# A change to a kernel

A Trainium2 kernel in Tile for eight cores. Each change is traced through the code before it is run; then its result is given, and at the end why.

## The inputs

From the reference program:

~~~python
kernel_name = 'mk_seq_postln_d1_jaxref_r4_c9b5e2'
~~~

The reference program's inputs, by name, type and shape, before any split over the cores:

~~~text
L0_attn_x: bfloat16 [8, 2048, 256]
L0_attn_Wq: bfloat16 [256, 256]
L0_attn_bq: bfloat16 [256]
L0_attn_Wk: bfloat16 [256, 256]
L0_attn_bk: bfloat16 [256]
L0_attn_Wv: bfloat16 [256, 256]
L0_attn_bv: bfloat16 [256]
L0_attn_Wo: bfloat16 [256, 256]
L0_attn_bo: bfloat16 [256]
L0_attn_rw: bfloat16 [16, 16, 64]
L0_ffn_Wg: bfloat16 [256, 1024]
L0_ffn_bg: bfloat16 [1024]
L0_ffn_Wu: bfloat16 [256, 1024]
L0_ffn_bu: bfloat16 [1024]
L0_ffn_Wd: bfloat16 [1024, 256]
L0_ffn_bd: bfloat16 [256]
L0_ffn_Wq: bfloat16 [256, 512]
L0_ffn_keys: bfloat16 [4, 64, 2, 64]
L0_ffn_down_embed: bfloat16 [1024, 256]
L0_ffn_up_embed: bfloat16 [1024, 256]
~~~

## The kernel

This version passes the check below.

~~~python
import concourse.bass as bass
import concourse.tile as tile
from concourse import mybir
from concourse.masks import make_identity
F32 = mybir.dt.float32
BF16 = mybir.dt.bfloat16
I32 = mybir.dt.int32
ALU = mybir.AluOpType
ACTF = mybir.ActivationFunctionType
AX = mybir.AxisListType
def input_shard_spec():
    return {"L0_attn_x": (("core_a", "core_b", "hbm"), None, None)}
def kernel(tc: tile.TileContext, ins: dict, outs: list) -> None:
    nc = tc.nc
    out = outs[0][:]
    x_in = ins["L0_attn_x"][:]
    A = lambda n: ins["L0_attn_" + n][:]
    Fi = lambda n: ins["L0_ffn_" + n][:]
    V, S, P, T = nc.vector, nc.scalar, nc.gpsimd, nc.tensor
    EPS = 1e-6
    LNEPS = 1e-5
    from contextlib import ExitStack
    with ExitStack() as st:
        pool = lambda name, bufs: st.enter_context(tc.sbuf_pool(name=name, bufs=bufs))
        psum = lambda name, bufs: st.enter_context(tc.psum_pool(name=name, bufs=bufs))
        cp = pool("const", 1)
        px = pool("px", 3)
        p2 = pool("p2", 2)
        pa_st = ExitStack()
        pa = pa_st.enter_context(tc.sbuf_pool(name="pa", bufs=1))
        pa3 = pa_st.enter_context(tc.sbuf_pool(name="pa3", bufs=3))
        ps_mm = psum("ps_mm", 4)
        ps_y = psum("ps_y", 1)
        ps_sm = psum("ps_sm", 2)
        ps_g = psum("ps_g", 1)
        MM = lambda: ps_mm.tile([128, 512], F32, name="mm", tag="mm")
        SM = lambda shape, dt, name: ps_sm.tile(shape, dt, name=name, tag="sm")
        Y2 = lambda: ps_y.tile([128, 512], F32, name="yy2", tag="yy2")
        warm = cp.tile([128, 1], F32, name="warm")
        P.memset(warm[:], 0.0)
        warm2 = cp.tile([128, 1], F32, name="warm2")
        S.activation(out=warm2[:], in_=warm[:], func=ACTF.Silu)
        wz = cp.tile([128, 128], BF16, name="wz")
        V.memset(wz[:], 0.0)
        wp_ = ps_y.tile([128, 512], F32, name="yy2", tag="yy2")
        for _ in range(22):
            T.matmul(wp_[:, 0:128], wz[:], wz[:], start=True, stop=True)
        x_sb = pa.tile([128, 16, 256], BF16, name="x_sb")
        xv = x_in[0].rearrange("(p t) d -> p t d", t=16)
        wk = cp.tile([128, 2, 256], BF16, name="wk")
        wv = cp.tile([128, 2, 256], BF16, name="wv")
        wq = cp.tile([128, 2, 256], BF16, name="wq")
        wo = cp.tile([128, 2, 256], BF16, name="wo")
        rwl = pa.tile([128, 2, 64], BF16, name="rwl")
        brow = cp.tile([128, 2, 256], BF16, name="brow")
        bcol_in = pa.tile([32, 128], BF16, name="bcol_in")
        bk_in = pa.tile([2, 128], BF16, name="bk_in")
        wg = cp.tile([128, 2, 1024], BF16, name="wg")
        wu = cp.tile([128, 2, 1024], BF16, name="wu")
        de = cp.tile([128, 8, 256], BF16, name="de")
        ue = cp.tile([128, 8, 256], BF16, name="ue")
        wd = cp.tile([128, 8, 256], BF16, name="wd")
        wfq = pa.tile([128, 2, 4, 2, 64], BF16, name="wfq")
        keys = pa.tile([128, 2, 128], BF16, name="keys")
        ident = cp.tile([128, 128], BF16, name="ident")
        make_identity(nc, ident[:])
        bvb = pa.tile([128, 256], BF16, name="bvb")
        cen = cp.tile([128, 2, 256], BF16, name="cen")
        P.memset(cen[:], -1.0 / 256)
        for dc in range(2):
            V.tensor_tensor(out=cen[:, dc, dc * 128:dc * 128 + 128], in0=cen[:, dc, dc * 128:dc * 128 + 128],
                            in1=ident[:], op=ALU.add)
        V.memset(brow[:], 0.0)
        w2 = lambda a: a.rearrange("(c p) e -> p c e", p=128)
        vec = lambda a: a.rearrange("(c p) -> c p", p=128)
        ld = nc.sync.dma_start
        ld2 = nc.scalar.dma_start
        ld(out=x_sb[:, 0:4, :], in_=xv[:, 0:4, :])
        ld2(out=wk[:], in_=w2(A("Wk")))
        ld(out=bk_in[:], in_=vec(A("bk")))
        ld2(out=bcol_in[16:18, :], in_=vec(A("bq")))
        ld(out=x_sb[:, 4:8, :], in_=xv[:, 4:8, :])
        ld2(out=rwl[:], in_=A("rw").rearrange("(c h) e f -> (h e) c f", c=2))
        ld(out=wv[:], in_=w2(A("Wv")))
        ld2(out=bcol_in[0:8, :], in_=vec(Fi("bg")))
        ld2(out=bcol_in[8:16, :], in_=vec(Fi("bu")))
        ld(out=x_sb[:, 8:12, :], in_=xv[:, 8:12, :])
        ld(out=wq[:], in_=w2(A("Wq")))
        ld(out=x_sb[:, 12:16, :], in_=xv[:, 12:16, :])
        ld(out=bvb[:], in_=A("bv").partition_broadcast(128))
        ld(out=wo[:], in_=w2(A("Wo")))
        ld(out=brow[0:1, 0, :], in_=A("bo").unsqueeze(0))
        ld(out=brow[0:1, 1, :], in_=Fi("bd").unsqueeze(0))
        ld(out=keys[:], in_=w2(Fi("keys").rearrange("h k p n -> (h k) (p n)")))
        for dc in range(2):
            src = Fi("Wq")[dc * 128:(dc + 1) * 128, :].rearrange("d (p h n) -> d p h n", p=2, h=4)
            for pp in range(2):
                ld(out=wfq[:, dc, :, pp, :], in_=src[:, pp])
        ld(out=de[:], in_=w2(Fi("down_embed")))
        ld(out=wg[:], in_=w2(Fi("Wg")))
        ld(out=wu[:], in_=w2(Fi("Wu")))
        ld(out=wd[:], in_=w2(Fi("Wd")))
        ld(out=ue[:], in_=w2(Fi("up_embed")))
        hm_i = cp.tile([128, 8], I32, name="hm_i")
        P.iota(hm_i[:], [[-16, 8]], base=0, channel_multiplier=1)
        hm1 = cp.tile([128, 8], BF16, name="hm1")
        hm = cp.tile([128, 8], BF16, name="hm")
        V.tensor_scalar(out=hm1[:], in0=hm_i[:], scalar1=0.0, scalar2=None, op0=ALU.is_ge)
        V.scalar_tensor_tensor(out=hm[:], in0=hm_i[:], scalar=15.0, in1=hm1[:], op0=ALU.is_le, op1=ALU.mult)
        rwb = cp.tile([128, 2, 8, 64], BF16, name="rwb")
        rwf = rwb[:].rearrange("p c h f -> p c (h f)")
        ones0 = cp.tile([128, 128], BF16, name="ones0")
        P.memset(ones0[:], 0.0)
        P.memset(ones0[0:1, :], 1.0)
        epsc = cp.tile([128, 128], BF16, name="epsc")
        P.memset(epsc[:], EPS)
        kvm = cp.tile([128, 8, 34], BF16, name="kvm")
        P.memset(kvm[:], 0.0)
        P.memset(kvm[0:64, :, 0:16], 1.0)
        P.memset(kvm[0:64, :, 32:33], 1.0)
        P.memset(kvm[64:128, :, 16:32], 1.0)
        P.memset(kvm[64:128, :, 33:34], 1.0)
        kio = cp.tile([128, 512], I32, name="kio")
        P.iota(kio[:], [[0, 8], [1, 64]], base=0, channel_multiplier=0)
        iotaJ = cp.tile([128, 128, 2], BF16, name="iotaJ")
        P.iota(iotaJ[:], [[1, 128], [0, 2]], base=0, channel_multiplier=0, allow_small_or_imprecise_dtypes=True)
        mhalf = cp.tile([128, 4], F32, name="mhalf")
        P.memset(mhalf[:], -0.5)
        iota8 = cp.tile([128, 8, 32], BF16, name="iota8")
        P.iota(iota8[:], [[1, 8], [0, 32]], base=0, channel_multiplier=0, allow_small_or_imprecise_dtypes=True)
        tokm = cp.tile([128, 4, 32], BF16, name="tokm")
        P.memset(tokm[:], 0.0)
        for q in range(4):
            P.memset(tokm[32 * q:32 * q + 32, q, :], 1.0)
        BG = lambda c: bcol[:, c:c + 1]
        BU = lambda c: bcol[:, 8 + c:9 + c]
        BQ = lambda m: bcol[:, 16 + m:17 + m]
        BK = lambda m: bkcol[:, m:m + 1]
        fold = pa.tile([128, 8, 128], F32, name="fold")
        def centre(w, n):
            h = 128
            P.tensor_tensor(out=fold[:, 0:n, 0:h], in0=w[:, :, 0:h], in1=w[:, :, h:2 * h], op=ALU.add)
            while h > 1:
                h //= 2
                P.tensor_tensor(out=fold[:, 0:n, 0:h], in0=fold[:, 0:n, 0:h], in1=fold[:, 0:n, h:2 * h], op=ALU.add)
            P.tensor_scalar(out=fold[:, 0:n, 0:1], in0=fold[:, 0:n, 0:1], scalar1=-1.0 / 256, scalar2=None, op0=ALU.mult)
            P.tensor_tensor(out=w[:], in0=w[:], in1=fold[:, 0:n, 0:1].to_broadcast([128, n, 256]), op=ALU.add)
        centre(wo, 2)
        centre(brow, 2)
        centre(wd, 8)
        centre(ue, 8)
        xT = cp.tile([128, 2, 2048], BF16, name="xT")
        vext = pa.tile([128, 16, 8, 34], BF16, name="vext")
        P.memset(vext[:, :, :, 32:34], 1.0)
        bcol = cp.tile([128, 18], F32, name="bcol")
        bkcol = cp.tile([128, 2], F32, name="bkcol")
        kvm2 = cp.tile([128, 8, 34], BF16, name="kvm2")
        P.memset(kvm2[:, :, 32:34], 0.0)
        epsn = cp.tile([128, 8, 2], BF16, name="epsn")
        P.memset(epsn[:], 1.0 / 128)
        kvx = ps_g.tile([128, 8, 34], F32, name="kvx", tag="g")
        deT = cp.tile([128, 2, 1024], BF16, name="deT")
        keyT = cp.tile([128, 2, 128], BF16, name="keyT")
        wfqT = cp.tile([128, 4, 256], BF16, name="wfqT")
        wsim = cp.tile([128, 2, 512], BF16, name="wsim")
        kvb = cp.tile([128, 8, 34], BF16, name="kvb")
        dp = st.enter_context(tc.tile_pool(name="land", bufs=1, space=bass.MemoryType.DRAM))
        every = [dp.tile([8, 128, 1024], BF16, name="every0"), dp.tile([8, 128, 512], BF16, name="every1")]
        lastland = [cp.tile([128, 8, 256], BF16, name="ll%d" % t) for t in range(4)]
        ET = mybir.EngineType
        qTs, qps = {}, {}
        def q_chunks(b, PS=None, dve=()):
            bs = slice(b * 512, b * 512 + 512)
            def qT_piece(m):
                if m == 0:
                    qTs[b] = p2.tile([128, 2, 512], BF16, name="qT")
                    qps[b] = p2.tile([128, 8, 512], BF16, name="qp")
                pp = (PS or MM)()
                for dc in range(2):
                    T.matmul(pp[:], wq[:, dc, m * 128:m * 128 + 128], xT[:, dc, bs], start=dc == 0, stop=dc == 1)
                S.activation(out=qTs[b][:, m, :], in_=pp[:], func=ACTF.Identity, bias=BQ(m), scale=1.0)
            def qp_piece(pr):
                m, r = pr // 4, pr % 4
                pp = (PS or MM)()
                T.matmul(pp[:], rwf[:, m, r * 128:r * 128 + 128], qTs[b][:, m, :], start=True, stop=True)
                if pr in dve:
                    V.tensor_scalar(out=qps[b][:, pr, :], in0=pp[:], scalar1=0.0, scalar2=None, op0=ALU.max)
                else:
                    S.activation(out=qps[b][:, pr, :], in_=pp[:], func=ACTF.Relu)
            return [lambda m=m: qT_piece(m) for m in range(2)] + [lambda p=p: qp_piece(p) for p in range(8)]
        def x_transpose(b):
            bs = slice(b * 512, b * 512 + 512)
            tp = SM([128, 2, 512], BF16, "tp")
            for t in range(4):
                for dc in range(2):
                    T.transpose(tp[:, dc, t * 128:t * 128 + 128], x_sb[:, 4 * b + t, dc * 128:dc * 128 + 128], ident[:])
            if b == 0:
                for dc in range(2):
                    V.tensor_copy(out=xT[:, dc, bs], in_=tp[:, dc])
            else:
                S.copy(out=xT[:, :, bs], in_=tp[:])
        kTs = {}
        def k_proj(b, m):
            bs = slice(b * 512, b * 512 + 512)
            if m == 0:
                kTs[b] = pa.tile([128, 2, 512], BF16, name="kT%d" % (b % 2))
            pp = MM()
            for dc in range(2):
                T.matmul(pp[:], wk[:, dc, m * 128:m * 128 + 128], xT[:, dc, bs], start=dc == 0, stop=dc == 1)
            S.activation(out=kTs[b][:, m, :], in_=pp[:], func=ACTF.Identity, bias=BK(m), scale=1.0)
        def v_pair(tt0):
            vp = Y2()
            for u in range(2):
                for dc in range(2):
                    T.matmul(vp[:, u * 256:u * 256 + 256], xT[:, dc, (tt0 + u) * 128:(tt0 + u) * 128 + 128], wv[:, dc, :],
                             start=dc == 0, stop=dc == 1)
            S.activation(out=vext[:, tt0:tt0 + 2, :, 0:32].rearrange("p t a b -> p (t a) b"),
                         in_=vp[:].rearrange("p (a b) -> p a b", b=32), func=ACTF.Copy)
        kpts = {}
        def k_feat(tt):
            b, t = tt // 4, tt % 4
            kpts[tt] = pa3.tile([128, 2, 4, 128], BF16, name="kpt")
            for m in range(2):
                pp = MM()
                T.matmul(pp[:], kTs[b][:, m, t * 128:t * 128 + 128], rwf[:, m, :], start=True, stop=True)
                V.tensor_scalar(out=kpts[tt][:, m].rearrange("p r f -> p (r f)"), in0=pp[:], scalar1=0.0, scalar2=EPS,
                                op0=ALU.max, op1=ALU.add)
        def kv_acc(tt):
            for pr in range(8):
                T.matmul(kvx[:, pr, :], kpts[tt][:, pr // 4, pr % 4, :], vext[:, tt, pr, :],
                         start=(tt == 0 and pr == 0), stop=tt == 15, skip_group_check=True)
        def wsim_part(dc, pp):
            wp = MM()
            for h in range(4):
                T.matmul(wp[:, h * 64:h * 64 + 64], wfqT[pp * 64:pp * 64 + 64, h, dc * 128:dc * 128 + 128],
                         keyT[pp * 64:pp * 64 + 64, h // 2, (h % 2) * 64:(h % 2) * 64 + 64], start=True, stop=True)
            (V.tensor_copy if dc else S.copy)(out=wsim[:, dc, pp * 256:pp * 256 + 256], in_=wp[:, 0:256])
        def deT_part(dc, half):
            tp = ps_mm.tile([128, 4, 128], BF16, name="tp2", tag="mm")
            for c in range(4):
                T.transpose(tp[:, c, :], de[:, half * 4 + c, dc * 128:dc * 128 + 128], ident[:])
            V.tensor_copy(out=deT[:, dc, half * 512:half * 512 + 512], in_=tp[:].rearrange("p a b -> p (a b)"))
        with tc.manual_schedule(engines={ET.PE, ET.Activation, ET.DVE}):
            x_transpose(0)
            bct = SM([128, 32], BF16, "bct")
            T.transpose(bct[:, 0:2], bk_in[:], ident[0:2, 0:2])
            V.tensor_copy(out=bkcol[:], in_=bct[:, 0:2])
            k_proj(0, 0)
            k_proj(0, 1)
            for c in range(2):
                V.tensor_tensor(out=rwb[:, c], in0=rwl[:, c].unsqueeze(1).to_broadcast([128, 8, 64]),
                                in1=hm[:].unsqueeze(2).to_broadcast([128, 8, 64]), op=ALU.mult)
            q0 = q_chunks(0, lambda: SM([128, 512], F32, "qps"))
            for tt in range(16):
                b = tt // 4
                if tt % 2 == 0:
                    v_pair(tt)
                if b < 3:
                    if tt % 4 == 1:
                        x_transpose(b + 1)
                    elif tt % 4 == 2:
                        k_proj(b + 1, 0)
                    elif tt % 4 == 3:
                        k_proj(b + 1, 1)
                    elif tt == 4:
                        bct = SM([128, 32], BF16, "bct")
                        T.transpose(bct[:, 0:18], bcol_in[0:18, :], ident[0:18, 0:18])
                        V.tensor_copy(out=bcol[:], in_=bct[:, 0:18])
                        q0.pop(0)()
                    elif tt == 8:
                        q0.pop(0)()
                else:
                    q0.pop(0)()
                k_feat(tt)
                if b == 3:
                    q0.pop(0)()
                if tt >= 2:
                    kv_acc(tt - 2)
            V.tensor_tensor(out=kvm2[:, :, 0:32], in0=bvb[:].rearrange("p (a b) -> p a b", b=32), in1=kvm[:, :, 0:32],
                            op=ALU.mult)
            kv_acc(14)
            tp = SM([128, 2, 128], BF16, "tp3")
            for c in range(2):
                T.transpose(tp[:, c, :], keys[:, c, :], ident[:])
            S.copy(out=keyT[:], in_=tp[:])
            kv_acc(15)
            t1 = pa.tile([128, 8, 34], F32, name="t1")
            V.tensor_tensor(out=t1[:], in0=kvm2[:], in1=kvx[:, :, 32:33].to_broadcast([128, 8, 34]), op=ALU.mult)
            kvf = pa.tile([128, 8, 34], F32, name="kvf")
            V.tensor_tensor(out=kvf[:], in0=kvx[:], in1=kvm[:], op=ALU.mult)
            V.tensor_tensor(out=kvb[:], in0=kvf[:], in1=t1[:], op=ALU.add)
            tp = SM([128, 4, 256], BF16, "tp4")
            for h in range(4):
                for dc in range(2):
                    T.transpose(tp[:, h, dc * 128:dc * 128 + 128], wfq[:, dc, h].rearrange("d p n -> d (p n)"), ident[:])
            S.copy(out=wfqT[:], in_=tp[:])
        pa_st.close()
        p3 = st.enter_context(tc.sbuf_pool(name="p3", bufs=3, reuse_waits="tile"))
        p4 = st.enter_context(tc.sbuf_pool(name="p4", bufs=4, reuse_waits="tile"))
        p5 = st.enter_context(tc.sbuf_pool(name="p5", bufs=2, reuse_waits="tile"))
        def ln_stats(yp):
            sq = p3.tile([128, 256], BF16, name="sq")
            ss = p3.tile([128, 1], F32, name="ss")
            S.activation(out=sq[:], in_=yp, func=ACTF.Square, accum_out=ss[:])
            rs = p3.tile([128, 1], F32, name="rs")
            P.tensor_scalar(out=rs[:], in0=ss[:], scalar1=1.0 / 256, scalar2=LNEPS, op0=ALU.mult, op1=ALU.add)
            P.tensor_tensor(out=rs[:], in0=rs[:], in1=mhalf[:, 0:1], op=ALU.pow)
            return rs[:]
        def ln_pair(b, ts):
            B = blk[b]
            mv = p3.tile([128, 2, 2], F32, name="mvp")
            for i, t in enumerate(ts):
                bst = p3.tile([128, 6], F32, name="bst")
                V.bn_stats(out=bst[:], in_=B.yp[t])
                V.bn_aggr(out=mv[:, i, :], in_=bst[:])
            rs = p3.tile([128, 2], F32, name="rsp")
            P.tensor_scalar(out=rs[:], in0=mv[:, :, 1], scalar1=LNEPS, scalar2=None, op0=ALU.add)
            P.tensor_tensor(out=rs[:], in0=rs[:], in1=mhalf[:, 0:2], op=ALU.pow)
            for i, t in enumerate(ts):
                B.ln[t] = rs[:, i:i + 1]
        class Blk:
            pass
        blk = [Blk() for _ in range(4)]
        def A1p(b, t):
            B = blk[b]
            if t == 0:
                B.ob = p2.tile([128, 4, 256], BF16, name="obf")
                B.oT = p2.tile([128, 2, 512], BF16, name="oT")
                B.x1 = p2.tile([128, 4, 256], BF16, name="x1")
                B.x1T = px.tile([128, 2, 512], BF16, name="x1T")
                B.tv = p2.tile([128, 2, 16, 8], F32, name="tv")
                B.yp, B.ln, B.at, B.sp = {}, {}, {}, {}
            qp = qps[b]
            if b == 0 and t >= 2:
                at = ps_mm.tile([128, 8, 34], F32, name="atm", tag="mm")
            else:
                at = SM([128, 8, 34], F32, "at")
            T.matmul(at[:], epsc[:], kvb[:], start=True, stop=False, skip_group_check=True)
            T.matmul(at[:, :, 32:34], epsc[:], epsn[:], start=False, stop=False, skip_group_check=True)
            for pr in range(8):
                T.matmul(at[:, pr, :], qp[:, pr, t * 128:t * 128 + 128], kvb[:, pr, :], start=False, stop=pr == 7,
                         skip_group_check=True)
            B.at[t] = at
        def A1v(b, t):
            B = blk[b]
            at = B.at[t]
            rn = p3.tile([128, 8, 2], F32, name="rn")
            V.reciprocal(out=rn[:], in_=at[:, :, 32:34])
            V.tensor_tensor(out=B.ob[:, t, :].rearrange("p (a h d) -> p a h d", a=8, h=2),
                            in0=at[:, :, 0:32].rearrange("p a (h d) -> p a h d", h=2),
                            in1=rn[:].unsqueeze(3).to_broadcast([128, 8, 2, 16]), op=ALU.mult)
        def A2(b, t):
            B = blk[b]
            tp = SM([128, 2, 128], BF16, "tpo")
            for dc in range(2):
                T.transpose(tp[:, dc, :], B.ob[:, t, dc * 128:dc * 128 + 128], ident[:])
            S.copy(out=B.oT[:, :, t * 128:t * 128 + 128], in_=tp[:])
        def A3p(b, t):
            B = blk[b]
            gs = slice(b * 512 + t * 128, b * 512 + t * 128 + 128)
            GB = lambda: ps_g.tile([128, 512], F32, name="gb", tag="g")
            YS = lambda: SM([128, 512], F32, "ys")
            yp = (MM if b else (Y2, GB, YS, YS)[t])()[:, 0:256]
            T.matmul(yp, ones0[:], brow[:, 0, :], start=True, stop=False)
            for dc in range(2):
                T.matmul(yp, xT[:, dc, gs], cen[:, dc, :], start=False, stop=False)
            for dc in range(2):
                T.matmul(yp, B.oT[:, dc, t * 128:t * 128 + 128], wo[:, dc, :], start=False, stop=dc == 1)
            B.yp[t] = yp
        def A3v(b, t):
            blk[b].ln[t] = ln_stats(blk[b].yp[t])
        def A3b(b, t):
            B = blk[b]
            rs = B.ln[t]
            S.activation(out=B.x1[:, t, :], in_=B.yp[t], func=ACTF.Copy, scale=rs)
        def A4(b, t):
            B = blk[b]
            if b == 0:
                tp = ps_mm.tile([128, 2, 128], BF16, name="tpm", tag="mm")
            else:
                tp = SM([128, 2, 128], BF16, "tpo")
            for dc in range(2):
                T.transpose(tp[:, dc, :], B.x1[:, t, dc * 128:dc * 128 + 128], ident[:])
            (V.tensor_copy if b == 1 else S.copy)(out=B.x1T[:, :, t * 128:t * 128 + 128], in_=tp[:])
        def A5p(b, t):
            B = blk[b]
            sp = SM([128, 512], F32, "sim")
            for dc in range(2):
                T.matmul(sp[:], B.x1T[:, dc, t * 128:t * 128 + 128], wsim[:, dc, :], start=dc == 0, stop=dc == 1)
            B.sp[t] = sp
        def A5v(b, t):
            B = blk[b]
            sp = B.sp[t]
            pk = p5.tile([128, 512], I32, name="pk")
            V.scalar_tensor_tensor(out=pk[:], in0=sp[:].bitcast(I32), scalar=-64, in1=kio[:],
                                   op0=ALU.bitwise_and, op1=ALU.bitwise_or)
            pkf = pk[:].bitcast(F32)
            for pp in range(2):
                for h in range(4):
                    V.max(out=B.tv[:, pp, t * 4 + h, :], in_=pkf[:, (pp * 4 + h) * 64:(pp * 4 + h) * 64 + 64])
        def A1(b, t):
            A1p(b, t)
            A1v(b, t)
        def A3(b, t):
            A3p(b, t)
            A3v(b, t)
        def A5(b, t):
            A5p(b, t)
            A5v(b, t)
        SEGS = [(0, 1, 8, 0), (1, 2, 4, 8), (2, 4, 2, 12), (4, 8, 1, 16)]
        def K1(b):
            B = blk[b]
            tv = B.tv
            ti = p2.tile([128, 2, 16, 8], I32, name="ti")
            V.tensor_scalar(out=ti[:], in0=tv[:].bitcast(I32), scalar1=63, scalar2=None, op0=ALU.bitwise_and)
            tx = p2.tile([128, 16, 8], I32, name="tx")
            V.tensor_scalar(out=tx[:], in0=ti[:, 0], scalar1=64, scalar2=1023, op0=ALU.mult, op1=ALU.min)
            B.cv = p2.tile([128, 16, 20], F32, name="cv")
            B.cj = p2.tile([128, 16, 20], I32, name="cj")
            for (a0, a1, nb, off) in SEGS:
                na = a1 - a0
                shp = [128, 16, na, nb]
                P.tensor_tensor(out=B.cv[:, :, off:off + na * nb].rearrange("p g (a b) -> p g a b", a=na),
                                in0=tv[:, 0, :, a0:a1].unsqueeze(3).to_broadcast(shp),
                                in1=tv[:, 1, :, 0:nb].unsqueeze(2).to_broadcast(shp), op=ALU.add)
                V.tensor_tensor(out=B.cj[:, :, off:off + na * nb].rearrange("p g (a b) -> p g a b", a=na),
                                in0=tx[:, :, a0:a1].unsqueeze(3).to_broadcast(shp),
                                in1=ti[:, 1, :, 0:nb].unsqueeze(2).to_broadcast(shp), op=ALU.bitwise_or)
        def K2(b):
            B = blk[b]
            cpk = p2.tile([128, 16, 20], I32, name="cpk")
            V.scalar_tensor_tensor(out=cpk[:], in0=B.cv[:].bitcast(I32), scalar=-1024, in1=B.cj[:],
                                   op0=ALU.bitwise_and, op1=ALU.bitwise_or)
            B.sel = p2.tile([128, 16, 8], F32, name="sel")
            for g in range(16):
                V.max(out=B.sel[:, g, :], in_=cpk[:, g, :].bitcast(F32))
            B.df = p2.tile([128, 16, 8], F32, name="df")
            V.tensor_tensor(out=B.df[:], in0=B.sel[:], in1=B.sel[:, :, 0:1].to_broadcast([128, 16, 8]), op=ALU.subtract)
        def K3(b):
            B = blk[b]
            si = B.sel[:].rearrange("p a b -> p (a b)").bitcast(I32)
            li = p2.tile([128, 128], I32, name="li")
            V.tensor_scalar(out=li[:], in0=si, scalar1=127, scalar2=None, op0=ALU.bitwise_and)
            hi = p2.tile([128, 128], I32, name="hi")
            V.tensor_scalar(out=hi[:], in0=si, scalar1=7, scalar2=7, op0=ALU.logical_shift_right, op1=ALU.bitwise_and)
            lb = p2.tile([128, 128], BF16, name="lb")
            P.tensor_copy(out=lb[:], in_=li[:])
            hb = p2.tile([128, 128], BF16, name="hb")
            P.tensor_copy(out=hb[:], in_=hi[:])
            B.lb, B.hb = lb, hb
        def K4(b):
            B = blk[b]
            lb, hb = B.lb, B.hb
            B.lT = p2.tile([128, 4, 32], BF16, name="lT")
            hT = p2.tile([128, 4, 32], BF16, name="hT")
            V.transpose(B.lT[:].rearrange("p a b -> p (a b)"), lb[:])
            V.transpose(hT[:].rearrange("p a b -> p (a b)"), hb[:])
            sm = p2.tile([128, 16], F32, name="smx")
            V.tensor_reduce(out=sm[:], in_=B.ex[:], axis=AX.X, op=ALU.add)
            rc = p2.tile([128, 16], F32, name="rc")
            V.reciprocal(out=rc[:], in_=sm[:])
            pb = p2.tile([128, 16, 8], BF16, name="pb")
            V.tensor_tensor(out=pb[:], in0=B.ex[:], in1=rc[:].unsqueeze(2).to_broadcast([128, 16, 8]), op=ALU.mult)
            pT = p2.tile([128, 4, 32], BF16, name="pT")
            V.transpose(pT[:].rearrange("p a b -> p (a b)"), pb[:].rearrange("p a b -> p (a b)"))
            B.X = p2.tile([128, 4, 8, 32], BF16, name="X")
            V.tensor_tensor(out=B.X[:], in0=hT[:].unsqueeze(2).to_broadcast([128, 4, 8, 32]),
                            in1=iota8[:].unsqueeze(1).to_broadcast([128, 4, 8, 32]), op=ALU.is_equal)
            B.pm = p2.tile([128, 4, 4, 32], BF16, name="pm")
            P.tensor_tensor(out=B.pm[:], in0=pT[:].unsqueeze(2).to_broadcast([128, 4, 4, 32]),
                            in1=tokm[:].unsqueeze(1).to_broadcast([128, 4, 4, 32]), op=ALU.mult)
            B.Y, B.XP = {}, {}
        def onehot(b, s):
            B = blk[b]
            t, hh = s // 2, s % 2
            free = {5: "wg", 6: "wu", 7: "deT"}
            if b == 3 and s in free:
                Y = cp.tile([128, 8, 128, 2], BF16, name=free[s])
            else:
                Y = p4.tile([128, 8, 128, 2], BF16, name="Y")
            lv = B.lT[:, t, hh * 16:hh * 16 + 16].rearrange("p (a b) -> p a b", b=2).unsqueeze(2)
            V.tensor_tensor(out=Y[:], in0=lv.to_broadcast([128, 8, 128, 2]),
                            in1=iotaJ[:].unsqueeze(1).to_broadcast([128, 8, 128, 2]), op=ALU.is_equal)
            B.Y[s] = Y
        def xprod(b, s):
            B = blk[b]
            t, hh = s // 2, s % 2
            if hh == 0:
                B.XP[t] = p3.tile([128, 8, 4, 32], BF16, name="XP")
            cs = slice(4 * hh, 4 * hh + 4)
            (V if hh and (b < 3 or t < 2) else P).tensor_tensor(out=B.XP[t][:, cs], in0=B.X[:, t, cs].unsqueeze(2).to_broadcast([128, 4, 4, 32]),
                            in1=B.pm[:, t].unsqueeze(1).to_broadcast([128, 4, 4, 32]), op=ALU.mult)
        def guz_gu(b, c):
            B = blk[b]
            if c == 0:
                B.hid = p2.tile([128, 8, 512], BF16, name="hid")
                B.Sz = p2.tile([128, 8, 512], BF16, name="Sz")
                B.ot = p2.tile([128, 4, 256], BF16, name="ot")
                B.y2, B.ln2, B.Pt, B.G = {}, {}, {}, {}
            cs_ = slice(c * 128, c * 128 + 128)
            x1T = B.x1T
            gp = MM()
            for dc in range(2):
                T.matmul(gp[:], wg[:, dc, cs_], x1T[:, dc, :], start=dc == 0, stop=dc == 1)
            sg = p3.tile([128, 512], BF16, name="sg")
            S.activation(out=sg[:], in_=gp[:], func=ACTF.Silu, bias=BG(c), scale=1.0)
            up = MM()
            for dc in range(2):
                T.matmul(up[:], wu[:, dc, cs_], x1T[:, dc, :], start=dc == 0, stop=dc == 1)
            us = p3.tile([128, 512], BF16, name="us")
            S.activation(out=us[:], in_=up[:], func=ACTF.Identity, bias=BU(c), scale=1.0)
            P.tensor_tensor(out=B.hid[:, c, :], in0=us[:], in1=sg[:], op=ALU.mult)
        def guz_z(b, c):
            B = blk[b]
            zp = MM()
            for dc in range(2):
                T.matmul(zp[:], deT[:, dc, c * 128:c * 128 + 128], B.x1T[:, dc, :], start=dc == 0, stop=dc == 1)
            S.activation(out=B.Sz[:, c, :], in_=zp[:], func=ACTF.Silu)
        def Gp(b, s):
            B = blk[b]
            t, hh = s // 2, s % 2
            if hh == 0:
                B.Pt[t] = p2.tile([128, 8, 4, 2, 16], BF16, name="Pt")
            if b < 3 or s == 0:
                G = ps_g.tile([128, 8, 4, 16], F32, name="G", tag="g")
            else:
                G = ps_mm.tile([128, 8, 4, 16], F32, name="G", tag="mm")
            for i in range(16):
                T.matmul(G[:, :, :, i], B.Y[s][:, i // 2, :, i % 2], B.XP[t][:, :, :, hh * 16 + i], start=True, stop=True)
            B.G[s] = G
            if b >= 2:
                B.G[s] = p5.tile([128, 8, 4, 16], BF16, name="gs")
                S.copy(out=B.G[s][:], in_=G[:])
        def Gv(b, s):
            B = blk[b]
            t, hh = s // 2, s % 2
            Szv = B.Sz[:].rearrange("p c (t q h s) -> p c t q h s", t=4, q=4, h=2)
            V.tensor_tensor(out=B.Pt[t][:, :, :, hh, :], in0=B.G[s][:], in1=Szv[:, :, t, :, hh, :], op=ALU.mult)
        def y2_mlp(b, t):
            B = blk[b]
            ts = slice(t * 128, t * 128 + 128)
            YS = lambda: SM([128, 512], F32, "ys")
            yp = (YS if b == 3 and t != 1 else Y2)()[:, 0:256]
            T.matmul(yp, ones0[:], brow[:, 1, :], start=True, stop=False)
            for dc in range(2):
                T.matmul(yp[:, dc * 128:dc * 128 + 128], B.x1T[:, dc, ts], ident[:], start=False, stop=False)
            for c in range(8):
                T.matmul(yp, B.hid[:, c, ts], wd[:, c, :], start=False, stop=False)
            B.y2[t] = yp
        def y2_exp(b, t):
            B = blk[b]
            yp = B.y2[t]
            for c in range(8):
                T.matmul(yp, B.Pt[t][:, c].rearrange("p q h s -> p (q h s)"), ue[:, c, :], start=False, stop=c == 7)
        def y2_v(b, t):
            blk[b].ln2[t] = ln_stats(blk[b].y2[t])
        def ln2_apply(b, t):
            B = blk[b]
            rs = B.ln2[t]
            S.activation(out=B.ot[:, t, :], in_=B.y2[t], func=ACTF.Copy, scale=rs)
        grp = [list(range(8))]
        cch = []
        outr = out.rearrange("r (p t) d -> r p t d", t=16)
        outp = out.rearrange("r (p t) d -> p r t d", t=16)
        lands = []
        def send(cc, i, land, b, t0, t1):
            ot = blk[b].ot[:, t0:t1, :].rearrange("p t d -> p (t d)")
            T0, T1 = 4 * b + t0, 4 * b + t1
            in_dram = any(land is e for e in every)
            if in_dram:
                land = land[:]
            inc = cc.remote_dma_broadcast_einops(land, ot, remote_sem=cc.sems[i],
                                                 repeat="R p f -> S R p f" if in_dram else "R p f -> S p R f")
            cc.wait_inc(cc.sems[i], inc, acquire=[land])
            if in_dram:
                ld(out=outr[:, :, T0:T1, :].rearrange("r p t d -> r p (t d)"), in_=land)
            else:
                ld(out=outp[:, :, T0:T1, :].rearrange("p r t d -> p r (t d)"), in_=land)
        def send_first():
            with tc.collective(replica_groups=grp, shared_outs=[every[0][:]], sems=1) as cc:
                send(cc, 0, every[0], 0, 0, 4)
        def open_sends():
            lands.extend([cp.tile([128, 8, 512], BF16, name="xT"), p2.tile([128, 8, 512], BF16, name="qp"),
                          p2.tile([128, 2, 8, 256], BF16, name="qp")])
            cm = tc.collective(replica_groups=grp, shared_outs=[e[:] for e in every[1:] + lands + lastland], sems=9)
            cch.append((cm, cm.__enter__()))
        def send_tile(t):
            send(cch[0][1], 4 + t, lastland[t][:], 3, t, t + 1)
        def expk(b):
            B = blk[b]
            B.ex = p2.tile([128, 16, 8], F32, name="ex")
            S.activation(out=B.ex[:], in_=B.df[:], func=ACTF.Exp)
        with tc.manual_schedule(engines={ET.PE, ET.Activation, ET.DVE, ET.Pool}):
            q1 = q_chunks(1, dve=range(8))
            nq = lambda: q1.pop(0)()
            for t in range(4):
                A1p(0, t)
            A1v(0, 0)
            A1v(0, 1)
            A2(0, 0)
            A1v(0, 2)
            A2(0, 1)
            A3p(0, 0)
            A1v(0, 3)
            A2(0, 2)
            A3p(0, 1)
            A2(0, 3)
            nq()
            A3p(0, 2)
            A3p(0, 3)
            ln_pair(0, (0, 1))
            ln_pair(0, (2, 3))
            A3b(0, 0)
            A3b(0, 1)
            nq()
            for i in range(2):
                wsim_part(0, i)
            A4(0, 0)
            A4(0, 1)
            nq()
            deT_part(0, 0)
            A3b(0, 2)
            A3b(0, 3)
            nq()
            for i in range(2):
                wsim_part(1, i)
            A4(0, 2)
            A4(0, 3)
            nq()
            deT_part(1, 0)
            nq()
            for p in range(-1, 3):
                qn = q_chunks(p + 3, dve=()) if p + 3 < 4 else []
                a = p + 2 if p < 2 else None
                for k in range(8):
                    t, hh = k // 2, k % 2
                    def qpop():
                        for _ in range(2 if k >= 6 else 1):
                            if qn:
                                qn.pop(0)()
                    inA = lambda i: a is not None and 0 <= i < 4
                    if p == 1 and k == 7:
                        open_sends()
                    if p >= 0:
                        Gp(p, k)
                    if k < 4:
                        A5p(p + 1, k)
                    if p < 0 and k == 0:
                        guz_gu(0, 0)
                        for _ in range(2):
                            nq()
                        guz_z(0, 0)
                        for _ in range(2):
                            nq()
                    if inA(k):
                        A1p(a, k)
                    if p < 0 and 1 <= k < 3:
                        deT_part(k - 1, 1)
                    if hh == 0:
                        if t > 0 and p >= 0:
                            y2_v(p, t - 1)
                        elif t == 0 and p > 0:
                            y2_v(p - 1, 3)
                    if inA(k - 3):
                        A3v(a, k - 3)
                    if inA(k - 4):
                        A4(a, k - 4)
                    if p >= 0 or k > 0:
                        guz_gu(p + 1, k)
                    if k == 5:
                        expk(p + 1)
                    if inA(k - 1):
                        A2(a, k - 1)
                    if inA(k - 3):
                        A3b(a, k - 3)
                    if p >= 0 and hh == 1:
                        y2_mlp(p, t)
                    if p >= 0 or k > 0:
                        guz_z(p + 1, k)
                    qpop()
                    if p >= 0 and k == 0:
                        Gv(p, k)
                    if inA(k):
                        A1v(a, k)
                    if p >= 0 and k > 0:
                        Gv(p, k)
                    if k < 4:
                        A5v(p + 1, k)
                    if inA(k - 2):
                        A3p(a, k - 2)
                    if p >= 0 and hh == 1:
                        y2_exp(p, t)
                    if k == 3:
                        K1(p + 1)
                    elif k == 4:
                        K2(p + 1)
                        K3(p + 1)
                    elif k == 6:
                        K4(p + 1)
                    if p >= 0 and k < 6:
                        xprod(p, k + 2)
                        onehot(p, k + 2)
                    elif k >= 6:
                        xprod(p + 1, k - 6)
                        onehot(p + 1, k - 6)
                    if hh == 0:
                        if t > 0 and p >= 0:
                            ln2_apply(p, t - 1)
                        elif t == 0 and p > 0:
                            ln2_apply(p - 1, 3)
                    elif k == 1 and p == 1:
                        send_first()
                    elif k == 1 and p == 2:
                        send(cch[0][1], 0, lands[0][:], 1, 0, 2)
                        send(cch[0][1], 1, every[1], 1, 2, 4)
                    elif k == 5 and p == 2:
                        send(cch[0][1], 2, lands[1][:], 2, 0, 2)
                    elif k == 7 and p == 2:
                        send(cch[0][1], 3, lands[2][:, 0], 2, 2, 3)
            def one(s):
                if s < 8:
                    onehot(3, s)
            def two(t):
                xprod(3, 2 * t)
                xprod(3, 2 * t + 1)
            xprod(3, 2)
            Gp(3, 0)
            Gp(3, 1)
            y2_v(2, 3)
            one(2)
            xprod(3, 3)
            Gv(3, 0)
            y2_mlp(3, 0)
            Gp(3, 2)
            Gv(3, 1)
            one(3)
            ln2_apply(2, 3)
            send(cch[0][1], 8, lands[2][:, 1], 2, 3, 4)
            two(2)
            two(3)
            one(4)
            Gv(3, 2)
            y2_mlp(3, 1)
            y2_exp(3, 0)
            Gp(3, 3)
            one(5)
            Gv(3, 3)
            Gp(3, 4)
            y2_v(3, 0)
            y2_mlp(3, 2)
            one(6)
            Gv(3, 4)
            ln2_apply(3, 0)
            send_tile(0)
            y2_exp(3, 1)
            Gp(3, 5)
            one(7)
            Gv(3, 5)
            y2_v(3, 1)
            ln2_apply(3, 1)
            send_tile(1)
            y2_mlp(3, 3)
            Gp(3, 6)
            Gv(3, 6)
            Gp(3, 7)
            Gv(3, 7)
            y2_exp(3, 2)
            y2_v(3, 2)
            ln2_apply(3, 2)
            send_tile(2)
            y2_exp(3, 3)
            y2_v(3, 3)
            ln2_apply(3, 3)
            send_tile(3)
            cch[0][0].__exit__(None, None, None)
~~~

## The check

Each version is built for the chip and then run in the instruction-level simulator with its race detector on. The run must end, and the outputs must be finite and agree with the reference within bounds. A version can fail by a data race, a semaphore race, a deadlock, NaN or inf, wrong values, a read of memory that it has not written, or a refusal by the build. The simulator fills memory that was never written with NaN and refuses most reads of bytes that still belong to an earlier tile. Tile gives a tile its slot at its first write; tiles of one tag take their slots in the order in which the code first writes them, while other ready work may be reordered; a deadlock over slots is found when the kernel is built.

## Change 1, to the kernel above

~~~diff
--- before.py
+++ after.py
@@ -630,7 +630,7 @@
             deT_part(1, 0)
             nq()
             for p in range(-1, 3):
-                qn = q_chunks(p + 3, dve=()) if p + 3 < 4 else []
+                qn = q_chunks(p + 3, dve=(0, 2, 3, 5, 7) if p < 0 else ()) if p + 3 < 4 else []
                 a = p + 2 if p < 2 else None
                 for k in range(8):
                     t, hh = k // 2, k % 2
@@ -638,6 +638,14 @@
                         for _ in range(2 if k >= 6 else 1):
                             if qn:
                                 qn.pop(0)()
+                    def kst():
+                        if k == 3:
+                            K1(p + 1)
+                        elif k == 4:
+                            K2(p + 1)
+                            K3(p + 1)
+                        elif k == 6:
+                            K4(p + 1)
                     inA = lambda i: a is not None and 0 <= i < 4
                     if p == 1 and k == 7:
                         open_sends()
@@ -677,6 +685,8 @@
                         y2_mlp(p, t)
                     if p >= 0 or k > 0:
                         guz_z(p + 1, k)
+                    if p < 0 and k >= 4:
+                        kst()
                     qpop()
                     if p >= 0 and k == 0:
                         Gv(p, k)
@@ -690,13 +700,8 @@
                         A3p(a, k - 2)
                     if p >= 0 and hh == 1:
                         y2_exp(p, t)
-                    if k == 3:
-                        K1(p + 1)
-                    elif k == 4:
-                        K2(p + 1)
-                        K3(p + 1)
-                    elif k == 6:
-                        K4(p + 1)
+                    if p >= 0 or k < 4:
+                        kst()
                     if p >= 0 and k < 6:
                         xprod(p, k + 2)
                         onehot(p, k + 2)
~~~

### Trace

1. The hunks in order.
 - Hunk 1: for `p < 0` (p = -1), `q_chunks(2, ...)` gets `dve=(0, 2, 3, 5, 7)`. Pieces 0, 2, 3, 5 and 7 of `qps[2]` are evacuated from tag `mm` by `V.tensor_scalar` instead of `S.activation`.
 - Hunk 2: a closure `kst` holds the K1 / K2+K3 / K4 choice.
 - Hunk 3: for p = -1 and k >= 4, `kst()` is called before `qpop()`.
 - Hunk 4: the old place calls `kst()` for `p >= 0 or k < 4`. No PSUM tile, shape or tag is added.

2. Do the calls of K1 to K4 stay complete and single? For p = -1, k = 3 meets `if p >= 0 or k < 4`, so K1(0) keeps its place. k = 4 and k = 6 meet `p < 0 and k >= 4` only. For p = 0, 1, 2 every call goes through the second place. `kst` reads `k` and `p` when called, in the same trip that defines it, so late binding changes nothing. Each K runs once per block.

3. Do the moved K's find their inputs? K2(0) reads `B.cv` and `B.cj`, which K1(0) writes at k = 3. `expk(0)` at k = 5 reads `B.df`, which K2 wrote at k = 4. K4(0) at k = 6 reads `B.ex` from k = 5 and `B.lb`, `B.hb` from K3 at k = 4. `xprod(0, 0)` and `onehot(0, 0)` at k = 6 still come after K4(0) and read `B.X`, `B.pm`, `B.lT`. At k >= 4 `A1v` and `A5v` are not called, so the move only crosses `qpop` and `A3p(1, 2)`. That move is sound.

4. Is the new Vector operand form legal? `V.tensor_scalar(out=qps[b][:, pr, :], in0=pp[:], scalar1=0.0, scalar2=None, op0=ALU.max)` takes one fp32 PSUM input and writes bf16 to SBUF. The PSUM page of the Trainium skill allows VectorE one tensor input from PSUM and limits narrow dtypes only for writes into PSUM. max(x, 0) equals Relu, so the values agree.

5. When does each piece pop at p = -1? `q_chunks` returns two `qT_piece`s, then eight `qp_piece`s. `qpop` takes one per trip up to k = 5 and two at k = 6 and k = 7.
 - k = 0: qT 0. k = 1: qT 1. k = 2: qp 0 (Vector, new). k = 3: qp 1 (Scalar).
 - k = 4: qp 2 (Vector). k = 5: qp 3 (Vector). k = 6: qp 4, 5. k = 7: qp 6, 7.
 So the first Vector piece falls in k = 2, a trip in which `A1v` and `A5v` are still running.

6. What does each engine hold, in order, in the trip p = -1, k = 2 (a = 1)? The block is `tc.manual_schedule(engines={ET.PE, ET.Activation, ET.DVE, ET.Pool})`, which names both engines concerned, so their code order is taken as the queue order.
 - PE: `A5p(0, 2)`; `A1p(1, 2)`; `deT_part(1, 1)`; `guz_gu(0, 2)`; `A2(1, 1)`; `guz_z(0, 2)`; qp 0's matmul; `A3p(1, 0)`.
 - DVE: `deT_part`'s copy; qp 0's max (new here); `A1v(1, 2)`; `A5v(0, 2)`.
 `A1v` and `A5v` stand after `qpop()` in the code: `if inA(k): A1v(a, k)` and `if k < 4: A5v(p + 1, k)`.

7. Which slots does tag `sm` have in that trip? `ps_sm = psum("ps_sm", 2)` gives two. The first writes by trip are:
 - k = 0: sim(0,0), at(1,0).
 - k = 1: sim(0,1), at(1,1), tpo from `A2(1, 0)`.
 - k = 2: sim(0,2), at(1,2), tpo from `A2(1, 1)`.
 `A1p` uses `SM` for b = 1, since `b == 0 and t >= 2` is false. Once sim(0,2) and at(1,2) have been written they occupy both slots. The tpo of `A2(1, 1)` therefore needs one of them released.

8. Who releases them? at(1,2) is read by `V.reciprocal(out=rn[:], in_=at[:, :, 32:34])` and the multiply after it, both in `A1v(1, 2)`. sim(0,2) is read by `V.scalar_tensor_tensor(out=pk[:], in0=sp[:].bitcast(I32), ...)` in `A5v(0, 2)`. All of these are on DVE, behind qp 0's max.

9. Does this close a cycle?
 - The max of qp 0 on DVE needs qp 0's matmul on PE.
 - That matmul stands behind `A2(1, 1)`'s transposes on PE, because `A2` is called before `guz_z` and `qpop`.
 - Those transposes need an `sm` slot, released only by `A1v(1, 2)` or `A5v(0, 2)`.
 - Both stand behind the max on DVE.
 That is a closed loop. The PE queue's early start of LDWEIGHTS does not help: the TensorE page of the Trainium skill keeps MATMULs in program order, and its SBUF/PSUM engine notes make VectorE strict FIFO. No third `sm` slot exists: the PSUM pools already take 4 + 1 + 2 + 1 = 8 banks.

10. Why is the loop absent before the change? With `dve=()`, qp 0's Relu is on Activation, behind `A2(1, 1)`'s copy and `guz_z`'s Silu. DVE goes directly from the deT copy to `A1v(1, 2)`, which needs only `A1p(1, 2)`; its slot frees, `A2(1, 1)` runs, and qp 0 follows. At k = 0 the Vector pieces of `q1` pop between `guz_gu` and `guz_z`, before `A1p(1, 0)`. No `A2` stands in that trip, so PE reaches them without needing a release from behind them.

11. Could the later Vector pieces also lock? At k = 4 there is no `A5v` or `A1v` behind qp 2. PE writes tpo of `A4(1, 0)` and of `A2(1, 3)`; the slots they need were held by sim(0,3), at(1,3) and `A2(1, 2)`'s tpo, released by k = 3's DVE work and Scalar copies. K2(0) ahead of qp 2 waits on Pool's adds of K1(0), which wait only on `tv` from earlier `A5v`s. No cycle appears there, nor at k = 5, 6 or 7, where DVE has no `sm` reader behind the piece in the same trip.

12. Weighing. The move of the K steps is sound, and the new operand form is legal and equal in value. The Vector evacuation of qp 0 at p = -1, k = 2 makes PE and DVE wait on each other over the two `sm` slots, on every run that keeps the two manual orders. A slot deadlock is found when the kernel is built, ahead of any value or race check. The forecast is a deadlock; the remaining doubt is only whether the manual schedule holds those orders strictly.

Verdict before the run: it deadlocks (chance of passing: 7 in 100).

### Result

The version deadlocked.

~~~text
concourse.bass_interp.DeadlockException: Deadlock detected!
Tile tpo_1096 (needed by I-1097, InstMatmult from kernel.py::356) is waiting for a slot of tag 'sm' of pool 'ps_sm' (bufs=2); all of that tag's slots are held by at_1068, sim_1065.
If the tiles on a line above must be live at the same time, raise bufs= for their tag or give some of them another tag.
Core 0, ins I-1098, InstMatmult from kernel.py::356 deadlocked waiting for instruction I-1097, InstMatmult from kernel.py::356 to start in instruction I-1098
Core 0, ins I-1099, InstTensorCopy from kernel.py::357 deadlocked waiting for instruction I-1098, InstMatmult from kernel.py::356 to complete in instruction I-1099
Core 0, ins I-1099, InstTensorCopy from kernel.py::357 deadlocked waiting for instruction I-1097, InstMatmult from kernel.py::356 to complete in instruction I-1099
Core 0, ins I-1101, InstMatmult from kernel.py::517 deadlocked waiting for instruction I-1098, InstMatmult from kernel.py::356 to start in instruction I-1101
Core 0, ins I-1102, InstMatmult from kernel.py::517 deadlocked waiting for instruction I-1101, InstMatmult from kernel.py::517 to start in instruction I-1102
Core 0, ins I-1103, InstActivation from kernel.py::518 deadlocked waiting for instruction I-1102, InstMatmult from kernel.py::517 to complete in instruction I-1103
Core 0, ins I-1103, InstActivation from kernel.py::518 deadlocked waiting for instruction I-1099, InstTensorCopy from kernel.py::357 to start in instruction I-1103
Core 0, ins I-1105, InstMatmult from kernel.py::185 deadlocked waiting for instruction I-1101, InstMatmult from kernel.py::517 to start in instruction I-1105
Core 0, ins I-1105, InstMatmult from kernel.py::185 deadlocked waiting for instruction I-1102, InstMatmult from kernel.py::517 to start in instruction I-1105
Core 0, ins I-1106, InstTensorScalarPtr from kernel.py::187 deadlocked waiting for instruction I-1105, I
~~~

## Trying a fix

Step 9 found this loop: tpo_1096, for I-1097, waits for one of tag 'sm''s two slots, held by at_1068 and sim_1065, and PE's I-1105 waits in turn. The message is cut after I-1105. A repair must take qp piece 0 off Vector; pieces 2, 3, 5, 7 may stay.

~~~diff
--- before.py
+++ after.py
@@ -631,5 +631,5 @@
             nq()
             for p in range(-1, 3):
-                qn = q_chunks(p + 3, dve=(0, 2, 3, 5, 7) if p < 0 else ()) if p + 3 < 4 else []
+                qn = q_chunks(p + 3, dve=(2, 3, 5, 7) if p < 0 else ()) if p + 3 < 4 else []
                 a = p + 2 if p < 2 else None
                 for k in range(8):
~~~

With piece 0 on Scalar, DVE passes from the deT copy to A1v(1, 2) and A5v(0, 2), whose reads release the sm slots for A2(1, 1). The remaining Vector pieces pop from k = 4, where no sm reader stands behind them in the trip. yp, gp and up hold at most three of four mm slots across A3b. The moved K steps keep their inputs, so a second hidden loop is the small remaining risk. Chance of passing: 93 in 100.

The patched version passed the check.

The run confirms that piece 0 on `S.activation` removes the loop; the patched version was not run on a chip. The patch cures the fault for the check and gives up one of five Vector evacuations. The K move and the other four pieces ran only together. The cause's "must take qp piece 0 off Vector" is too strong: the code also shows another place, `qpop()` called after `A1v` and `A5v` at k = 2, which was not run.

## Why change 1 failed

The deciding rule is that a slot is freed only when every use of its tile is done, here the reads on DVE, while `tc.manual_schedule` keeps PE and DVE in code order. The message prints the slot wait and the waits on PE up to I-1106; that `A1v(1, 2)` and `A5v(0, 2)` stand behind I-1106 on DVE is read from the code, because the message is cut. Before the change, `dve=()` put piece 0 on `S.activation`, so nothing on DVE stood between the deT copy and the readers that release the slots.

On a chip. The build stops while the instructions are being ordered, so no program exists and nothing reaches a chip.

The trace in hindsight. The forecast of the trace was right, and steps 6 to 9 decided it.

Step 10 is partly false: "the Vector pieces of `q1` pop between `guz_gu` and `guz_z`". Six of the ten pieces of `q1` are popped before the loop; of the remaining four, two pop between those calls and two after `guz_z(0, 0)`. All four still precede `A1p(1, 0)`, so its conclusion holds.

Step 11's "which wait only on `tv`" leaves out Pool order: the block names `ET.Pool`, so K1(0)'s adds also stand behind the Pool work of `A3v(1, 0)` and `guz_gu(0, 3)`. That work precedes K2(0) and piece 2 in the code, so the step's conclusion is unchanged.

The deadlock agrees with the strict manual orders that step 12 left in some doubt. The pass of the patched version agrees with step 11 that the later Vector pieces do not lock, and with step 3 that the move of the K steps is sound.

To carry over. When a PSUM evacuation moves to another engine under a manual schedule, list what stands behind it on that engine, and check whether its producing matmul stands behind a write that needs a slot which only those later instructions release.
